# A change to a kernel

A Trainium2 kernel in raw Bass. Each change is traced through the code before it is run; then its result is given, and at the end why.

## The inputs

The reference program's inputs, by name, type and shape:

~~~text
x: float32 [128, 32, 256]
ctx_1024: float32 [128, 257, 256]
L0_xattn_Wq: float32 [256, 256]
L0_xattn_bq: float32 [256]
L0_xattn_Wk: float32 [256, 256]
L0_xattn_bk: float32 [256]
L0_xattn_Wv: float32 [256, 256]
L0_xattn_bv: float32 [256]
L0_attn_Wq: float32 [128, 256]
L0_attn_bq: float32 [128]
L0_attn_Wk: float32 [128, 256]
L0_attn_bk: float32 [128]
L0_attn_Wv: float32 [128, 256]
L0_attn_bv: float32 [128]
L0_attn_Wo: float32 [256, 128]
L0_attn_bo: float32 [256]
L0_ffn_w1: float32 [1024, 256]
L0_ffn_w2: float32 [256, 1024]
L1_xattn_wq: float32 [16, 16, 16]
L1_xattn_bq: float32 [16, 16]
L1_xattn_wk: float32 [16, 16, 16]
L1_xattn_bk: float32 [16, 16]
L1_xattn_wv: float32 [16, 16, 16]
L1_xattn_bv: float32 [16, 16]
L1_xattn_wo: float32 [256, 256]
L1_xattn_bo: float32 [256]
L1_attn_Wq: float32 [256, 256]
L1_attn_bq: float32 [256]
L1_attn_Wk: float32 [256, 256]
L1_attn_bk: float32 [256]
L1_attn_Wv: float32 [256, 256]
L1_attn_bv: float32 [256]
L1_ffn_router_w: float32 [8, 256]
L1_ffn_w1: float32 [8, 256, 1024]
L1_ffn_w2: float32 [8, 1024, 256]
~~~

## The kernel

This version passes the check below. Parts that the changes do not touch are left out, as marked.

~~~python
from contextlib import ExitStack
import numpy as np
import concourse.bass as bass
from concourse import mybir
F32 = mybir.dt.float32
BF16 = mybir.dt.bfloat16
U32 = mybir.dt.uint32
I32 = mybir.dt.int32
ALU = mybir.AluOpType
ACT = mybir.ActivationFunctionType
AX = mybir.AxisListType.X
P = 128
S = 32
# ... lines 14 to 72 left out
        ps = top.enter_context(nc.psum_tensor("ps", [P, 8, 512], F32))
# ... lines 74 to 134 left out
        self.both = sb("rt_both", [P, GROUP, EXP])
# ... lines 136 to 385 left out
def stack_phase(nc, first, t_in, const, logits, ps, constants, consts_loaded, zero, contexts, w2, w2_in, table, table_in, tab_i, places, places_in, rt,
# ... lines 387 to 467 left out
    fold_in, first_in = sem("first_fold_weights_loaded"), sem("first_weights_loaded")
# ... lines 469 to 473 left out
    su_mm, su_cp = sem("setup_product"), sem("setup_copied")
    SU_CP, SU_Q = 7, 11
    su_q = sem("weights_quantised_step")
# ... lines 477 to 757 left out
    with nc.Block() as block:
        @block.sync
        def _(sp):
# ... lines 761 to 767 left out
            def load_batch(t, m, b):
                sp.dma_start(cT[m][:, b], t_in["cT"][t, :, b]).then_inc(c_in[m], 16)
                sp.dma_start(cn[m][:, b], t_in["cn"][t, :, b]).then_inc(c_in[m], 16)
                if b == NB - 1:
                    sp.dma_start(lastk[m], t_in["lastk"][t].rearrange("p (b d) -> p b d", b=NB)).then_inc(c_in[m], 16)
            def load_context(t, m):
                sp.dma_start(cT[m], t_in["cT"][t]).then_inc(c_in[m], 16)
                sp.dma_start(cn[m], t_in["cn"][t]).then_inc(c_in[m], 16)
                sp.dma_start(lastk[m], t_in["lastk"][t].rearrange("p (b d) -> p b d", b=NB)).then_inc(c_in[m], 16)
            def next_x(t):
                if t + RING < tiles:
                    W(sp, dve_s["cross0"], t, "x")
                    load_x(t + RING, t % RING)
            def next_batch(t, b):
                if t + RING < tiles:
                    W(sp, o1_ok, t, b + 1)
                    load_batch(t + RING, t % RING, b)
                elif b == NB - 1 and t < tiles - 1:
                    load_w2(t)
            save_x, save_norm, load_w2, saved = sync_steps(sp)
            def first_places():
                sp.wait_ge(rt.tab_ok, 2)
                sp.wait_ge(table_in, IN_FIRST * GROUP * TOPK * 16)
                sp.dma_start(places[0][:], table.rearrange("(p c) w -> p c w", c=ROW)[:, 0:EXP * tiles + 1, :]).then_inc(places_in[0], 16)
            def first_up_weights():
                e = sp.value_load(tab_i[0][0:1, bass.ds(0, 1)], min_val=0, max_val=EXP - 1)
                sp.dma_start(first.w1[:], t_in["m_w1"][e]).then_inc(first.w1_in[0], 16)
            def slot(s):
                if s == tiles - 2:
                    first_places()
                    first_up_weights()
                at(s, next_batch, 0)
                at(s, next_batch, 1)
                at(s + 3, next_x)
                at(s, next_batch, 2)
                at(s, next_batch, 3)
                at(s - 2, save_norm)
                at(s - 1, save_x)
            load_x(0, 0)
            sp.dma_start(full["x0_Wv"][:], t_in["x0_Wv"].rearrange("(h p) d -> p h d", p=P)).then_inc(first_in, 16)
            sp.dma_start(rows["x0_bv"][:], t_in["x0_bv"].partition_broadcast(P)).then_inc(first_in, 16)
            load_context(0, 0)
            for t in range(1, RING):
                load_x(t, t)
            for n, buf in a0_qkv.items():
                sp.dma_start(buf[:], t_in[n].rearrange("(h p) d -> p h d", p=P)).then_inc(wload, 16)
            sp.dma_start(a0_woT[:], t_in["a0_woT"]).then_inc(wload, 16)
            for n, buf in a0_col.items():
                sp.dma_start(buf[:], t_in[n]).then_inc(wload, 16)
            for n in ROWS[1:]:
                sp.dma_start(rows[n][:], t_in[n].partition_broadcast(P)).then_inc(wload, 16)
            sp.dma_start(full["a1_Wv"][:], t_in["a1_Wv"].rearrange("(h p) d -> p h d", p=P)).then_inc(wload, 16)
            sp.dma_start(router[:], t_in["router"].rearrange("(h p) e -> p h e", p=P)).then_inc(wload, 16)
            for t in range(1, RING):
                load_context(t, t)
            sp.wait_ge(zero_ok, 1)
            sp.dma_start(out[tiles], zero[:]).then_inc(zeroed, 16)
            sp.dma_start(xnorm[tiles], zero[:]).then_inc(zeroed, 16)
            sp.dma_start(entries[:], t_in["c_entries"]).then_inc(entries_in, 16)
            sp.dma_start(table.rearrange("(p c) w -> p c w", c=ROW)[:, 0:EXP * tiles + 1, :], t_in["c_table"]).then_inc(table_ok, 16)
            for s in SLOTS:
                slot(s)
            sp.wait_ge(zeroed, 32)
            for q in (0, 1):
                sp.wait_ge(x_saved[q], 16 + 16 * ((tiles - 2 - q + 1) // 2))
                sp.wait_ge(n_saved[q], 16 + 16 * ((tiles - 3 - q + 1) // 2))
        @block.tensor
        def _(pe):
            mm = nc.tensor.matmul
            tr = nc.tensor.transpose
            pe.wait_ge(zero_ok, 1)
            def keep_busy(n):
                for _ in range(n):
                    mm(ps[:, 3, 0:D], zero[:, 0:P], zero[:], start=True, stop=True)
            keep_busy(10)
            pe.wait_ge(fold_in, 48)
            for h in range(H):
                for k in range(H):
                    mm(ps[:, h, 0:D], setup_w["x0_Wq_T"][:, k, h * P:(h + 1) * P], setup_w["x0_Wk_T"][:, k, :], start=k == 0, stop=k == H - 1)
            for h in range(H):
# ... lines 848 to 854 stand in the diff
                pe.wait_ge(su_q, 3)
                mm(ps[:, 2, 2 * D - 2:2 * D], const["ones"][:], fw_abs[:], start=True, stop=True).then_inc(su_mm, 1)
            def setup_folds():
                pe.wait_ge(setup_in, 16 * NS)
# ... lines 859 to 864 stand in the diff
                    for h in range(H):
                        mm(ps[h * HS:(h + 1) * HS, 3, j * D:(j + 1) * D], bd["x1_wv"][:, h, j * OWN:(j + 1) * OWN], setup_w["x1_woT"][:, h, :], start=True, stop=True)
                for h in range(H):
                    mm(ps[:, 0, h:1 + h], bd["x1_wk"][:, h, :], cols["x1_bq"][:, h:h + 1], start=True, stop=True)
                for h in range(H):
                    for k in range(H):
                        mm(ps[:, 0, 8 + h:9 + h], setup_w["a1_Wk_T"][:, k, h * P:(h + 1) * P], cols["a1_bq"][:, k:k + 1], start=k == 0, stop=k == H - 1)
                pe.wait_ge(su_cp, 1)
                for k in range(H):
                    t = mm(ps[:, 1, 0:D], bv_rep[:, k, :], setup_w["x1_woT"][:, k, :], start=k == 0, stop=k == H - 1)
                t.then_inc(su_mm, 1)
            product, product_in_halves, route_counts, W_counts, s1_out, s1_norm_T, s1_q, s1_v_scores, s1_values, ro_norm_T, ro_logits = tensor_steps(pe)
            def c0_norm_T(t):
                W(pe, norm_s["cross0"], t, "norm")
                W_bank(pe, (t - 4, (o1_ok, 3)), (t - 2, (act_s["ffn"], "gelu0")), (t - 1, (act_s["cross0"], "q")))
                for h in range(H):
                    i = tr(bank(B["c0_norm_T"])[:, h * P:(h + 1) * P], xn["cross0"][:, h * P:(h + 1) * P], ident[:])
                i.then_inc(pe_s["cross0"].handle, 1)
            def c0_q(t):
                if t == 0:
                    keep_busy(3)
                W(pe, act_s["cross0"], t, "normT")
                for h in range(H):
                    i = product(bank(B["c0_q"])[:, h * P:(h + 1) * P], [(x0_A[:, k, h * P:(h + 1) * P], xnT["cross0"][:, k, :]) for k in range(H)])
                i.then_inc(pe_s["cross0"].handle, 1)
            def c0_scores(t):
                if t == 0:
                    keep_busy(1)
                m = t % RING
                W(pe, act_s["cross0"], t, "q")
                W_counts(t - 5)
                W_bank(pe, (t - 5, (dve_s["self1"], "x5")), (t - 2, (act_s["ffn"], "gelu1")), (t - 1, (act_s["cross0"], "probs")))
                pe.wait_ge(c_in[m], (t - m) // RING * C_IN + C_FIRST)
                for k in range(H):
# ... lines 899 to 906 stand in the diff
                W(pe, act_s["cross0"], t, "probs")
                W_bank(pe, (t - 3, (o1_ok, 1)), (t - 1, (dve_s["self0"], "masked")))
                for k in range(KT):
                    i = tr(bank(B["c0_probs_T"])[:, k * P:(k + 1) * P], prob["cross0"][:, k * P:(k + 1) * P], ident[:])
                i.then_inc(pe_s["cross0"].handle, 1)
            def c0_values(t):
                if t == 0:
                    keep_busy(1)
                W(pe, act_s["cross0"], t, "probsT")
                for k in range(KT):
# ... lines 917 to 922 stand in the diff
                W(pe, dve_s["cross0"], t, "att")
                for h in range(H):
                    i = tr(bank(B["c0_att_T"])[:, h * P:(h + 1) * P], att[:, h * P:(h + 1) * P], ident[:])
                i.then_inc(pe_s["cross0"].handle, 1)
            def c0_out(t):
                if t == 0:
                    keep_busy(1)
                W(pe, act_s["cross0"], t, "attT")
                product_in_halves(bank(B["c0_out"])[:, 0:D], [(attT["cross0"][:, k, :], full["x0_Wv"][:, k, :]) for k in range(H)]).then_inc(pe_s["cross0"].handle, 1)
                if t == 0:
                    setup_folds()
            def s0_norm_T(t):
                W(pe, norm_s["self0"], t, "norm")
                W_bank(pe, (t - 3, (o1_ok, 4)))
                for h in range(H):
                    i = tr(bank(B["s0_norm_T"])[:, h * P:(h + 1) * P], xn["self0"][:, h * P:(h + 1) * P], ident[:])
                i.then_inc(pe_s["self0"].handle, 1)
            def s0_qkv(t):
                if t == 0:
                    pe.wait_ge(wload, 16 * NW)
                W(pe, act_s["self0"], t, "normT")
                b = bank(B["s0_qkv"])
                for n, w in enumerate(("a0_Wq_T", "a0_Wk_T")):
                    product(b[:, n * P:(n + 1) * P], [(a0_qkv[w][:, k, :], xnT["self0"][:, k, :]) for k in range(H)])
                product(b[:, 2 * P:3 * P], [(xnT["self0"][:, k, :], a0_qkv["a0_Wv_T"][:, k, :]) for k in range(H)]).then_inc(pe_s["self0"].handle, 1)
            def s0_scores(t):
                W(pe, act_s["self0"], t, "qkv")
                for b in range(NB):
                    i = mm(bank(B["s0_scores"])[b * S:(b + 1) * S, 0:S], qT["self0"][:, 0, b * S:(b + 1) * S], kT[:, 0, b * S:(b + 1) * S], start=True, stop=True)
                i.then_inc(pe_s["self0"].handle, 1)
            def s0_values(t):
                W(pe, dve_s["self0"], t, "probsT")
                W_bank(pe, (t - 6, (dve_s["router"], "logits")), (t - 3, (dve_s["self1_in"], "x")), (t - 1, (dve_s["self0"], "x")))
                mm(bank(B["s0_values"])[:, 0:P], val["self0"][:, 0:HD], probT["self0"][:, 0, :], start=True, stop=True).then_inc(pe_s["self0"].handle, 1)
            def s0_out(t):
                W(pe, act_s["self0"], t, "attT")
                mm(bank(B["s0_out"])[:, 0:D], attT["self0"][:, 0, :], a0_woT[:], start=True, stop=True).then_inc(pe_s["self0"].handle, 1)
            def ff_in_T(t):
                W(pe, dve_s["ffn_in"], t, "quant")
                W_counts(t - 3)
                W_bank(pe, (t - 1, (act_s["query1"], "q")), (t + 1, (act_s["cross0"], "probs")))
                dst = bank(B["ff_in_T"]).bitcast(BF16)
                for h in range(H):
                    i = tr(dst[:, h * P:(h + 1) * P], xq[:, h * P:(h + 1) * P], identb[:])
                i.then_inc(pe_s["ffn_in"].handle, 1)
            def ff_up0(t):
                if t == 0:
                    pe.wait_ge(su_q, SU_Q)
                W(pe, act_s["ffn_in"], t, "inT")
                W_bank(pe, (t - 5, (act_s["router"], "normT")), (t - 2, (o1_ok, 2)), (t - 1, (dve_s["ffn"], "x")), (t + 1, (act_s["cross0"], "q")))
                product(bank(B["ff_up0"]), [(xqT[:, k, :], fw[0][:, k, 0:FF // 2]) for k in range(H)]).then_inc(pe_s["ffn"].handle, 1)
            def ff_up1(t):
                product(bank(B["ff_up1"]), [(xqT[:, k, :], fw[0][:, k, FF // 2:FF]) for k in range(H)]).then_inc(pe_s["ffn"].handle, 1)
            def ff_hidden_T(t):
                W(pe, dve_s["ffn"], t, "quant")
                W_bank(pe, (t + 2, (act_s["cross0"], "q")), (t - 2, (o1_ok, 3)))
                dst = bank(B["ff_hidden_T"]).bitcast(BF16)
                for k in range(FK):
                    i = tr(dst[:, k * P:(k + 1) * P], hq[:, k * P:(k + 1) * P], identb[:])
                i.then_inc(pe_s["ffn"].handle, 1)
            def ff_down(t):
                W(pe, act_s["ffn"], t, "hiddenT")
                product(bank(B["ff_down"])[:, 0:D], [(hqT[:, k, :], fw[1][:, k, :]) for k in range(FK)]).then_inc(pe_s["ffn"].handle, 1)
            def q1_norm_T(t):
                W(pe, norm_s["query1"], t, "norm")
                W_counts(t - 2)
                if t + 2 >= tiles:
                    W_bank(pe, (t - 3, (dve_s["self1"], "x5")))
                for h in range(H):
                    i = tr(bank(B["q1_norm_T"])[:, h * P:(h + 1) * P], xn["query1"][:, h * P:(h + 1) * P], ident[:])
                i.then_inc(pe_s["query1"].handle, 1)
            def q1_q(t):
                if t == 0:
                    pe.wait_ge(su_cp, SU_CP)
                W(pe, act_s["query1"], t, "normT")
                for h in range(H):
                    i = mm(bank(B["q1_q"])[:, h * P:(h + 1) * P], x1_B[:, h, :], xnT["query1"][:, h, :], start=True, stop=True)
                i.then_inc(pe_s["query1"].handle, 1)
            def unit_scores(t, u):
                if u == 0:
                    W(pe, blocks_s, t, "blocks")
                last = unit_before(t, u, 1)
                W_if(pe, last[0], t1_ok, 2 * last[1] + 2)
                for r in range(RG):
                    for h in range(H):
                        i = mm(ps[h * HS:(h + 1) * HS, r, 0:KEYS], qblk[t % 2][r * GD:(r + 1) * GD, h, u, :, :].rearrange("p e q -> p (e q)"),
                               cT[t % RING][r * GD:(r + 1) * GD, u, h, :], start=True, stop=True)
                i.then_inc(s1_ps.handle, 1)
            def unit_probs_T(t, u, j):
                W(pe, e1_ok, t, RG * u + 2 * j + 2)
                for r in (2 * j, 2 * j + 1):
                    for n in range(KT):
                        i = tr(ps[:, r, n * P:(n + 1) * P], p1[u % 2][:, r, n * P:(n + 1) * P], ident[:])
                i.then_inc(t1_ps.handle, 1)
            def values_of(t, u, b):
                if t == tiles - 1 and u == NB - 1:
                    W(pe, t1_ok, t, 2 * u + 2)
                for r in range(RG):
                    for n in range(KT):
                        for head in range(H * HG):
                            column = head // HG * (P // DH) + r * HG + head % HG
                            rows_of = slice(head * S, (head + 1) * S)
                            i = mm(b[rows_of, r * DH1:(r + 1) * DH1], p1T[u % 2][:, r, n, rows_of], cn_heads[t % RING][:, u, n, column, :], start=n == 0, stop=n == KT - 1)
                i.then_inc(v1_ps.handle, 1)
            def unit_values(t, u):
                if u == 0:
                    W_bank(pe, (t + 2, (dve_s["self0"], "masked")), (t - 1, (o1_ok, 4)))
                if u == 1:
                    W_bank(pe, (t + 1, (dve_s["ffn"], "x")), (t - 1, (o1_ok, 3)))
                if u == 2:
                    W_bank(pe, (t + 2, (act_s["ffn"], "gelu0")), (t - 3, (act_s["router"], "normT")))
                if u == 3:
                    W_bank(pe, (t + 3, (dve_s["cross0"], "x")), (t, (o1_ok, 1)))
                values_of(t, u, bank(B[f"V{u}"]))
            def slot(s):
                at(s, unit_probs_T, 1, 1)
                at(s + 1, ff_hidden_T)
                at(s - 4, ro_logits)
                at(s + 2, s0_scores)
                at(s, unit_scores, 2)
                at(s + 3, c0_scores)
                at(s, unit_values, 0)
                at(s + 1, ff_down)
                at(s, unit_probs_T, 2, 0)
                route_counts(s - 1)
                at(s + 3, c0_probs_T)
                at(s + 2, s0_values)
                at(s, unit_probs_T, 2, 1)
                at(s + 2, s0_out)
                at(s, unit_scores, 3)
                at(s + 1, q1_norm_T)
                at(s + 3, c0_values)
                at(s, unit_values, 1)
                at(s + 1, q1_q)
                at(s - 1, s1_norm_T)
                at(s + 3, c0_att_T)
                at(s - 3, ro_norm_T)
                at(s, unit_probs_T, 3, 0)
                at(s, unit_probs_T, 3, 1)
                at(s + 3, c0_out)
                at(s + 2, ff_in_T)
                at(s - 1, s1_q)
                at(s + 2, ff_up0)
                at(s + 2, ff_up1)
                at(s + 1, unit_scores, 0)
                at(s, unit_values, 2)
                at(s, unit_values, 3)
                at(s - 1, s1_v_scores)
                at(s + 4, c0_norm_T)
                at(s + 1, unit_probs_T, 0, 0)
                at(s + 3, s0_norm_T)
                at(s + 1, unit_probs_T, 0, 1)
                at(s + 4, c0_q)
                at(s + 1, unit_scores, 1)
                at(s + 3, s0_qkv)
                at(s, s1_out)
                at(s - 1, s1_values)
                at(s + 1, unit_probs_T, 1, 0)
            for s in SLOTS:
                slot(s)
# ... lines 1083 to 1088 stand in the diff
                nc.scalar.dma_start(cols[n][:], t_in[n]).then_inc(setup_in, 16)
            for n in SETUP[2:]:
                nc.scalar.dma_start(setup_w[n], t_in[n].rearrange("(h p) d -> p h d", p=P)).then_inc(setup_in, 16)
            for n, buf in bd.items():
                nc.scalar.dma_start(buf, t_in[n]).then_inc(setup_in, 16)
            act.wait_ge(su_first, FIRST)
            def c0_norm_T(t):
                W(act, pe_s["cross0"], t, "normT")
                A(xnT["cross0"][:], halves(bank(B["c0_norm_T"])), ACT.Copy).then_inc(act_s["cross0"].handle, 1)
            def c0_q(t):
                W(act, pe_s["cross0"], t, "q")
                for h in range(H):
                    i = A(qT["cross0"][:, h, :], halves(bank(B["c0_q"]))[:, h, :], ACT.Identity, bias=x0_c[:, h:h + 1])
                i.then_inc(act_s["cross0"].handle, 1)
            def c0_probs(t):
                W(act, dve_s["cross0"], t, "max")
                A(prob["cross0"][:], bank(B["c0_scores"])[:, 0:KEYS], ACT.Exp, bias=nmax["cross0"][:], accum_out=rsum["cross0"][:]).then_inc(act_s["cross0"].handle, 1)
            def c0_probs_T(t):
                W(act, pe_s["cross0"], t, "probsT")
                A(probT["cross0"][:], halves(bank(B["c0_probs_T"])), ACT.Copy).then_inc(act_s["cross0"].handle, 1)
            def c0_att_T(t):
                W(act, pe_s["cross0"], t, "attT")
                A(attT["cross0"][:], halves(bank(B["c0_att_T"])), ACT.Copy).then_inc(act_s["cross0"].handle, 1)
            def s0_norm_T(t):
                W(act, pe_s["self0"], t, "normT")
                A(xnT["self0"][:], halves(bank(B["s0_norm_T"])), ACT.Copy).then_inc(act_s["self0"].handle, 1)
            def s0_qkv(t):
                if t == 0:
                    act.wait_ge(wload, 16 * NW)
                W(act, pe_s["self0"], t, "qkv")
                b = bank(B["s0_qkv"])
                A(qT["self0"][:, 0, :], b[:, 0:P], ACT.Identity, bias=a0_col["a0_bq"][:])
                A(kT[:, 0, :], b[:, P:2 * P], ACT.Identity, bias=a0_col["a0_bk"][:])
                A(val["self0"][:, 0:HD], b[:, 2 * P:3 * P], ACT.Copy).then_inc(act_s["self0"].handle, 1)
            def s0_probs(t):
                W(act, dve_s["self0"], t, "max")
                A(prob["self0"][:], masked["self0"][:], ACT.Exp, bias=nmax["self0"][:], accum_out=rsum["self0"][:]).then_inc(act_s["self0"].handle, 1)
            def s0_values(t):
                W(act, pe_s["self0"], t, "values")
                A(attT["self0"][:, 0, :], bank(B["s0_values"])[:, 0:P], ACT.Identity, bias=a0_col["a0_bv"][:]).then_inc(act_s["self0"].handle, 1)
            def ff_in_T(t):
                W(act, pe_s["ffn_in"], t, "inT")
                A(xqT[:].rearrange("p h t -> p (h t)"), bank(B["ff_in_T"]).bitcast(BF16)[:, 0:H * P], ACT.Copy).then_inc(act_s["ffn_in"].handle, 1)
            def ff_gelu0(t):
                W(act, pe_s["ffn"], t, "up0")
                W(act, dve_s["ffn_in"], t, "dequant")
                A(hid[:, 0:FF // 2], bank(B["ff_up0"]), ACT.Gelu, scale=dq[:, 0:1]).then_inc(act_s["ffn"].handle, 1)
            def ff_gelu1(t):
                W(act, pe_s["ffn"], t, "up1")
                A(hid[:, FF // 2:FF], bank(B["ff_up1"]), ACT.Gelu, scale=dq[:, 0:1]).then_inc(act_s["ffn"].handle, 1)
            def exp_table(t):
                A(exp_ready[:], const["row"][:], ACT.Exp, scale=0.0)
            def ff_hidden_T(t):
                W(act, pe_s["ffn"], t, "hiddenT")
                A(hqT[:].rearrange("p k t -> p (k t)"), bank(B["ff_hidden_T"]).bitcast(BF16), ACT.Copy).then_inc(act_s["ffn"].handle, 1)
            def q1_norm_T(t):
                W(act, pe_s["query1"], t, "normT")
                A(xnT["query1"][:], halves(bank(B["q1_norm_T"])), ACT.Copy).then_inc(act_s["query1"].handle, 1)
            def q1_q(t):
                if t == 0:
                    act.wait_ge(su_cp, SU_CP)
                W(act, pe_s["query1"], t, "q")
                for h in range(H):
                    i = A(qT["query1"][:, h, :], halves(bank(B["q1_q"]))[:, h, :], ACT.Identity, bias=x1_c[:, h:h + 1])
                i.then_inc(act_s["query1"].handle, 1)
            def unit_probs(t, u, r):
                if r == 0:
                    last = unit_before(t, u, 2)
                    W_if(act, last[0], lv_ok, last[1] + 1)
                W(act, m1_ok, t, 2 * u + r // 2 + 1)
                A(p1[u % 2][:, r, :], ps[:, r, 0:KEYS], ACT.Exp, bias=nmax1[u % 2][:, r:r + 1]).then_inc(e1_ok.handle, 1)
            def unit_probs_T(t, u, j):
                W(act, t1_ps, t, 2 * u + j + 1)
                A(p1T[u % 2][:, 2 * j:2 * j + 2].rearrange("p r k t -> p r (k t)"), ps[:, 2 * j:2 * j + 2, 0:KT * P], ACT.Copy).then_inc(t1_ok.handle, 1)
            s1_norm_T, s1_v, s1_probs, ro_norm_T = scalar_steps(act)
            def second_exp(g):
                W(act, routed, g, "second")
                A(rt.gate_exp[:], rt.second[:], ACT.Exp).then_inc(rt.exp_ok, 1)
            def route_exp(s):
                g = group_at(s, 1)
# ... lines 1169 to 1288 left out
            def slot(s):
                at(s + 1, unit_scaled, 1)
                at(s + 2, q1_blocks)
                at(s + 1, unit_last, 3)
                at(s + 4, s0_rstd)
                at(s + 4, s0_bias)
                at(s + 1, unit_scaled, 2)
                at(s + 1, unit_scaled, 3)
                scatter_behind(s, s + 1, 3)
                at(s + 2, unit_last, 0)
                at(s + 2, q1_bias)
                at(s, s1_bias)
                at(s - 1, ro_rstd)
                if s == tiles - 3:
                    first_gather(0)
                at(s + 5, c0_bias)
                at(s + 2, unit_last, 1)
                at(s + 1, s1_rstd)
                at(s + 2, unit_scaled, 0)
                scatter_behind(s, s + 2, 0)
                if s == tiles - 3:
                    first_gather(1)
                at(s + 3, q1_rstd)
                at(s + 6, c0_rstd)
                at(s + 4, ff_rstd)
                at(s + 2, unit_last, 2)
            for s in SLOTS:
                slot(s)
        @block.vector
        def _(dve):
            v_ = nc.vector
            dve.wait_ge(su_mm, 1)
            v_.tensor_copy(x0_A[:], ps[:, 0:2, 0:D]).then_inc(su_first, 1)
            v_.tensor_copy(x0_c[:], ps[:, 5, 0:H]).then_inc(su_first, 1)
            dve.wait_ge(first_in, 32)
            v_.tensor_scalar(rows["x0_bv"][:], rows["x0_bv"][:], float(D) ** -0.5, None, ALU.mult).then_inc(su_first, 1)
            v_.tensor_scalar(full["x0_Wv"][:], full["x0_Wv"][:], float(D) ** -0.5, None, ALU.mult).then_inc(su_first, 1)
            def setup_sizes():
                dve.wait_ge(consts_loaded, 16)
                v_.tensor_copy(identb[:], ident[:]).then_inc(su_q, 1)
                dve.wait_ge(fw_in, 32)
                for n in (0, 1):
                    v_.tensor_reduce(fw_abs[:, n:n + 1], fw_raw[n], AX, ALU.add, apply_absolute_value=True).then_inc(su_q, 1)
            def setup_scales():
                dve.wait_ge(su_mm, 2)
                v_.tensor_scalar(fw_scale[:], ps[:, 2, 2 * D - 2:2 * D], 1.0 / (D * FF), EPS, ALU.mult, ALU.max).then_inc(su_q, 1)
                dve.wait_ge(su_q, 4)
                v_.reciprocal(fw_inv[:], fw_scale[:]).then_inc(su_q, 1)
                dve.wait_ge(su_q, 5)
                for n in (0, 1):
                    v_.tensor_scalar(fw_raw[n], fw_raw[n], fw_inv[:, n:n + 1], MAGIC, ALU.mult, ALU.add).then_inc(su_q, 1)
            def setup_rounded():
                dve.wait_ge(su_q, 7)
                for n in (0, 1):
                    v_.tensor_scalar(fw_raw[n], fw_raw[n], MAGIC, 1.0, ALU.subtract, ALU.min).then_inc(su_q, 1)
            def setup_bias_rows():
                dve.wait_ge(setup_in, 16 * NS)
                for h in range(H):
                    t = v_.tensor_copy(bv_rep[:, h, :], cols["x1_bv"][:, h:h + 1].to_broadcast([P, P]))
                t.then_inc(su_cp, 1)
            def setup_clipped():
                dve.wait_ge(su_q, 9)
                v_.tensor_scalar(fw[0][:].rearrange("p h f -> p (h f)"), fw_raw[0], -1.0, None, ALU.max).then_inc(su_q, 1)
                v_.tensor_scalar(fw[1][:].rearrange("p k d -> p (k d)"), fw_raw[1], -1.0, None, ALU.max).then_inc(su_q, 1)
            def setup_folds():
                dve.wait_ge(su_mm, 3)
                v_.tensor_copy(a1_A[:], ps[:, 0:2, D:2 * D]).then_inc(su_cp, 1)
                v_.tensor_copy(x1_B[:], halves(ps[:, 2, :])).then_inc(su_cp, 1)
                v_.tensor_copy(x1_W[:], ps[:, 3, :].rearrange("p (j d) -> p j d", j=2)).then_inc(su_cp, 1)
                v_.tensor_copy(x1_c[:], ps[:, 0, 0:H]).then_inc(su_cp, 1)
                v_.tensor_copy(a1_c[:], ps[:, 0, 8:8 + H]).then_inc(su_cp, 1)
                dve.wait_ge(wload, 16 * NW)
                v_.tensor_tensor(rows["x1_bo"][:], ps[:, 1, 0:D], rows["x1_bo"][:], ALU.add).then_inc(su_cp, 1)
            for q in (0, 1):
                dve.sem_inc(x_saved[q], 16)
                dve.sem_inc(n_saved[q], 16)
            moments, normalise, masked_max, inverse_sum, unit_own, unit_inverse, unit_turned, s1_x, s1_moments, s1_norm, s1_qT, s1_masked, in_blocks, s1_turned, s1_inv, s1_x5, ro_moments, ro_norm, ro_logits = vector_steps(dve)
            def c0_moments(t):
                m = t % RING
                dve.wait_ge(x_in[m], (t - m) * (32 // RING) + 32)
# ... lines 1369 to 1387 stand in the diff
                W(dve, bias_s["cross0"], t, "x_bias")
                W(dve, dve_s["cross0"], t, "inv")
                v_.scalar_tensor_tensor(x1[t % 2][:], bank(B["c0_out"])[:, 0:D], rinv["cross0"][:], xb["cross0"][:], ALU.mult, ALU.add).then_inc(dve_s["cross0"].handle, 1)
                if t == 0:
                    setup_bias_rows()
            def s0_moments(t):
                W(dve, dve_s["cross0"], t, "x")
                moments("self0", t, x1[t % 2][:])
            def s0_norm(t):
                normalise("self0", t, x1[t % 2][:], xn["self0"][:])
                if t == 0:
                    setup_clipped()
            def s0_masked(t):
                W(dve, pe_s["self0"], t, "scores")
                masked_max("self0", t, bank(B["s0_scores"])[:, 0:S], float(HD) ** -0.5, const["causal"])
            def s0_scaled(t):
                inverse_sum("self0", t)
                W(dve, dve_s["self0"], t, "inv")
                v_.scalar_tensor_tensor(in_blocks(spread[:]), prob["self0"][:].unsqueeze(1).broadcast_to([P, NB, S]), rinv["self0"][:], in_blocks(const["blocks"]), ALU.mult, ALU.mult).then_inc(dve_s["self0"].handle, 1)
                W(dve, dve_s["self0"], t, "scaled")
                v_.transpose(probT["self0"][:, 0, :], spread[:]).then_inc(dve_s["self0"].handle, 1)
                if t == 0:
                    setup_folds()
            def s0_x(t):
                W(dve, pe_s["self0"], t, "out")
                W(dve, bias_s["self0"], t, "x_bias")
                v_.tensor_tensor(x2[t % 2][:], bank(B["s0_out"])[:, 0:D], xb["self0"][:], ALU.add).then_inc(dve_s["self0"].handle, 1)
            def ff_moments(t):
                W(dve, dve_s["self0"], t, "x")
                moments("ffn_in", t, x2[t % 2][:])
            def row_scale(part, t, n, src):
                d, c = dve_s[part], slice(n, n + 1)
                v_.tensor_reduce(am[:, c], src[:], AX, ALU.max, apply_absolute_value=True).then_inc(d.handle, 1)
                W(dve, d, t, "absmax")
                v_.tensor_scalar(am[:, c], am[:, c], EPS, 1.0 / 127.0, ALU.max, ALU.mult).then_inc(d.handle, 1)
                W(dve, d, t, "clip")
                v_.reciprocal(qs[:, c], am[:, c]).then_inc(d.handle, 1)
                v_.tensor_scalar(dq[:, c], am[:, c], fw_scale[:, c], None, ALU.mult).then_inc(d.handle, 1)
            def quantise(part, t, n, src, rounded, q):
                d = dve_s[part]
                W(dve, d, t, "qscale")
                v_.tensor_scalar(rounded[:], src[:], qs[:, n:n + 1], MAGIC, ALU.mult, ALU.add).then_inc(d.handle, 1)
                W(dve, d, t, "rounded")
                v_.tensor_scalar(q[:], rounded[:], MAGIC, 127.0, ALU.subtract, ALU.min).then_inc(d.handle, 1)
            def ff_norm(t):
                normalise("ffn_in", t, x2[t % 2][:], xn["ffn_in"][:])
            def ff_quantise_in(t):
                if t == 0:
                    dve.wait_ge(su_q, SU_Q)
                W(dve, norm_s["ffn_in"], t, "norm")
                row_scale("ffn_in", t, 0, xn["ffn_in"])
                quantise("ffn_in", t, 0, xn["ffn_in"], xr, xq)
            def ff_hidden_scale(t):
                W(dve, act_s["ffn"], t, "gelu1")
                row_scale("ffn", t, 1, hid)
            def ff_quantise_hidden(t):
                quantise("ffn", t, 1, hid, hid, hq)
            def ff_x(t):
                W(dve, pe_s["ffn"], t, "down")
                W(dve, dve_s["ffn"], t, "dequant")
                W_if(dve, t - 1, bias_s["query1"], "x_bias")
                v_.scalar_tensor_tensor(x3[:], bank(B["ff_down"])[:, 0:D], dq[:, 1:2], x2[t % 2][:], ALU.mult, ALU.add).then_inc(dve_s["ffn"].handle, 1)
            def q1_moments(t):
                W(dve, dve_s["ffn"], t, "x")
                moments("query1", t, x3[:])
            def q1_norm(t):
                normalise("query1", t, x3[:], xn["query1"][:])
            def unit_max(t, u, j):
                if j == 0:
                    W(dve, s1_ps, t, u + 1)
                v_.tensor_reduce(nmax1[u % 2][:, 2 * j:2 * j + 2], ps[:, 2 * j:2 * j + 2, 0:KEYS], AX, ALU.max, negate=True).then_inc(m1_ok.handle, 1)
            RoutingOnVector(nc, dve, rt, const, cap, None).clear()
            rv = RoutingOnVector(nc, dve, rt, const, cap, lambda g: bank(B["rw"]), dve_s["router"])
            first_table = rv.block_table(0, 0, IN_FIRST * GROUP)
            def routing(s, j):
                first_turn = [rv.best, rv.shifted, rv.first_key, rv.first_top, rv.first_hot, rv.rest, rv.second, rv.second_key]
                second_turn = [rv.second_rank, rv.second_top, rv.second_hot, rv.run_0, rv.run_1, rv.run_2, rv.run_3, None]
                third_turn = [rv.sum, rv.share, rv.where, rv.second_share, rv.held, rv.kept, rv.both, rv.gate]
                fourth_turn = [rv.both_columns, rv.address, rv.address_sum, rv.whole, rv.column, rv.column_f, rv.place, None]
                for turn, steps in enumerate((first_turn, second_turn, third_turn, fourth_turn)):
# ... lines 1468 to 2002 left out
~~~

## The check

Each version is built for the chip and then run in the instruction-level simulator with its race detector on. The run must end, and the outputs must be finite and agree with the reference within bounds. A version can fail by a data race, a semaphore race, a deadlock, NaN or inf, wrong values, a read of memory that it has not written, or a refusal by the build. The simulator fills memory that was never written with NaN and refuses most reads of bytes that still belong to an earlier tile. The race detector takes semaphore waits and drains, with what follows from them, as order. Queue order serves between TensorE's matmuls and transposes, except in the row-tile case below; on another engine it does not order a compute instruction's write after an earlier compute instruction's read, whatever the distance. It also counts as data races, when nothing orders them, two engines on one PSUM bank and 32-partition quadrant, reads included; two matmuls from different row tiles of one tiling mode into one bank and quadrant; and two Pool instructions in which different Q7 cores both read or both write the same 16 partitions, the cores being counted from each operand's start partition. A wait on an engine's compute instruction covers its earlier compute instructions. Most reads of SBUF or PSUM bytes last written under another tensor's name are refused, padding included.

## Change 1, to the kernel above

~~~diff
--- before.py
+++ after.py
@@ -848,7 +848,7 @@
                 for k in range(H):
                     t = mm(ps[:, 5, h:h + 1], setup_w["x0_Wk_T"][:, k, h * P:(h + 1) * P], cols["x0_bq"][:, k:k + 1], start=k == 0, stop=k == H - 1)
             t.then_inc(su_mm, 1)
-            keep_busy(13)
+            keep_busy(3)
             pe.wait_ge(consts_loaded, 16)
             pe.wait_ge(su_first, FIRST)
             def setup_scales():
@@ -859,6 +859,7 @@
                 for h in range(H):
                     for k in range(H):
                         mm(ps[:, h, D:2 * D], setup_w["a1_Wq_T"][:, k, h * P:(h + 1) * P], setup_w["a1_Wk_T"][:, k, :], start=k == 0, stop=k == H - 1)
+                pe.wait_ge(su_q, 4)
                 for h in range(H):
                     mm(ps[:, 2, h * P:(h + 1) * P], bd["x1_wq"][:, h, :], bd["x1_wk"][:, h, :], start=True, stop=True)
                 for j in (0, 1):
@@ -899,8 +900,6 @@
                     for b in range(NB):
                         i = mm(bank(B["c0_scores"])[b * S:(b + 1) * S, 0:KEYS], qT["cross0"][:, k, b * S:(b + 1) * S], cT[m][:, b, k, :], start=k == 0, stop=k == H - 1)
                 i.then_inc(pe_s["cross0"].handle, 1)
-                if t == 0:
-                    setup_scales()
             def c0_probs_T(t):
                 if t == 0:
                     keep_busy(1)
@@ -917,6 +916,8 @@
                     for b in range(NB):
                         i = mm(bank(B["c0_values"])[b * S:(b + 1) * S, 0:D], probT["cross0"][:, k, b * S:(b + 1) * S], cn_heads[t % RING][:, b, k, :, 0:DH], start=k == 0, stop=k == KT - 1)
                 i.then_inc(pe_s["cross0"].handle, 1)
+                if t == 0:
+                    setup_scales()
             def c0_att_T(t):
                 if t == 0:
                     keep_busy(1)
@@ -1083,6 +1084,7 @@
         @block.scalar
         def _(act):
             A = nc.scalar.activation
+            act.wait_ge(first_in, 32)
             nc.scalar.dma_start(fw_raw[0].rearrange("p (h f) -> p h f", h=H), t_in["f1"].rearrange("(h p) f -> p h f", p=P)).then_inc(fw_in, 16)
             nc.scalar.dma_start(fw_raw[1].rearrange("p (k d) -> p k d", k=FK), t_in["f2"].rearrange("(k p) d -> p k d", p=P)).then_inc(fw_in, 16)
             for n in COLS:
@@ -1369,19 +1371,18 @@
                 moments("cross0", t, xin[m][:])
             def c0_norm(t):
                 normalise("cross0", t, xin[t % RING][:], xn["cross0"][:])
-                if t == 0:
-                    setup_sizes()
             def c0_max(t):
                 W(dve, pe_s["cross0"], t, "scores")
                 v_.tensor_reduce(nmax["cross0"][:], bank(B["c0_scores"])[:, 0:KEYS], AX, ALU.max, negate=True).then_inc(dve_s["cross0"].handle, 1)
             def c0_inv(t):
                 inverse_sum("cross0", t)
                 if t == 0:
-                    setup_scales()
+                    setup_sizes()
             def c0_att(t):
                 W(dve, pe_s["cross0"], t, "values")
                 v_.scalar_tensor_tensor(att[:], lastq[t % RING][:], prob["cross0"][:, KEYS - 1:KEYS], bank(B["c0_values"])[:, 0:D], ALU.mult, ALU.add).then_inc(dve_s["cross0"].handle, 1)
                 if t == 0:
+                    setup_scales()
                     setup_rounded()
             def c0_x(t):
                 W(dve, pe_s["cross0"], t, "out")
~~~

### Trace

1. The diff, hunk by hunk.
- PE: `keep_busy(13)` becomes `keep_busy(3)`, dummy matmuls into bank 3.
- PE `setup_folds`: `pe.wait_ge(su_q, 4)` added before the writes to bank 2.
- PE `setup_scales()` (bank 2, columns 2D-2:2D, `su_mm`) leaves `c0_scores(0)` and enters `c0_values(0)`.
- ACT: `act.wait_ge(first_in, 32)` added before its setup DMAs.
- DVE: `setup_sizes()` moves from `c0_norm(0)` to `c0_inv(0)`; `setup_scales()` moves from `c0_inv(0)` to `c0_att(0)`, ahead of `setup_rounded()`.

2. `keep_busy(3)` carries no semaphore. Bank 3 gets fewer writes at the same queue position, and the two waits behind it stay.

3. Does the ACT wait block for ever? SP issues `x0_Wv` and `x0_bv`, 16 each, right after `load_x(0, 0)` with no printed wait in front: 32 is the full count of `first_in`. The three `fold_in` loads are not among the ACT lines printed (those raise `fw_in` and `setup_in`); their issuer is left out. Even on ACT they would only be delayed.

4. The `su_q` count in DVE order: `identb` copy 1, two reduces 3, `fw_scale` 4, reciprocal 5, two scalings 7, rounding 9, clipping 11. This equals `SU_Q` = 11. Only DVE increments, and the order sizes, scales, rounded, clipped is kept provided `c0_inv(0)` precedes `c0_att(0)` and that precedes `s0_norm(0)`. The DVE `slot` order is left out. `su_mm` stays 1 (first folds), 2 (`setup_scales`), 3 (`setup_folds`), since `c0_values` precedes `c0_out` in the PE slot.

5. Is there a cycle at t = 0? PE issues values(0), then waits `su_q >= 3`. DVE reaches 3 in `c0_inv(0)`, which needs `rsum` from ACT's probs(0), `consts_loaded` and `fw_in` 32; none depends on values(0) or later PE work. DVE `c0_att(0)` waits "values", writes `att`, increments, and only then waits `su_mm >= 2`. PE's scale matmul sits before `c0_att_T(0)` and needs nothing from `att`. If DVE ran `c0_att` before `c0_inv`, `su_mm >= 2` would wait on `su_q >= 3` behind it, a cycle; the old code needed only sizes in `c0_norm`. The definitions run inv, att, x, and scores, max, probs, inv is the data chain, but the deciding line is unprinted.

6. `pe.wait_ge(su_q, 4)` in `setup_folds` is met in `c0_att(0)`, after `su_mm` 2, which PE has already raised. It orders the DVE read `ps[:, 2, 2 * D - 2:2 * D]` before `mm(ps[:, 2, h * P:(h + 1) * P], ...)`. With `ps[:, h, D:2 * D]` filling a 512-column bank, D = 256 and H = 2, so the matmuls ahead of the wait touch banks 0 and 1 only.

7. Other users of bank 2 between the scale matmul and its read. The Trainium skill, "PSUM — Partial Sum Buffer", states that two engines on one bank and quadrant collide even at disjoint columns. PE steps in that window at slot s = -3: `c0_att_T(0)` and `c0_out(0)`, in banks `B["c0_att_T"]` and `B["c0_out"]`; the table `B` is left out. The passing code bounds it: `setup_folds` writes banks 0 to 3 straight after `c0_out(0)` with no wait on DVE's read of `B["c0_out"]`, so that bank is above 3. `unit_scores` writes banks 0 to 3 (`r` up to 3) with waits only on `blocks_s` and `t1_ok`, while the named banks are guarded by `W_bank`, which points to all `B` banks lying in 4 to 7. `keep_busy(1)` writes bank 3. `c0_norm_T(1)` and `c0_q(1)` follow `setup_folds` in PE order.

8. Same-engine neighbours on DVE. `fw_abs` is written by the reduces and read by PE behind `su_q >= 3`. `fw_raw` is read by those reduces and overwritten by `tensor_scalar(fw_raw[n], ...)` behind `dve.wait_ge(su_q, 5)`, which covers increments 2 and 3. `setup_rounded` now follows directly, and its `wait_ge(su_q, 7)` orders it behind both scalings. `fw_scale` to reciprocal has wait 4. `identb` is first read in `ff_in_T(0)`, behind DVE's "quant", later on the DVE queue and behind `su_q >= 11`.

9. Waits that moved with the blocks. DVE's `consts_loaded` wait now comes after `c0_norm(0)` and `c0_max(0)` instead of at the end of `c0_norm(0)`; `c0_max` reads only PSUM behind "scores", and PE waited `consts_loaded` before that product, so the order follows through. `inverse_sum` is unprinted but likewise downstream. PE's `su_q >= 3` no longer stands before `c0_probs_T(0)` and `c0_values(0)`; these read `prob`, `ident`, `probT`, `cn_heads`, guarded by "probs", `consts_loaded`, "probsT" and `c_in`. DVE's `su_mm >= 2` no longer precedes the `att` write, which has its own wait on "values".

10. Trips t ≥ 1 run none of the moved blocks, and no per-tile count changes.

11. No printed line yields a fault. The riskiest access is the later DVE read of bank 2 against the fold writes, closed by `pe.wait_ge(su_q, 4)`. Open points are the DVE slot order and `B`. The forecast is a pass.

Verdict before the run: it passes the check (chance of passing: 82 in 100).

### Result

The version passed the check.

## Why change 1 passed

A near version failed with a data race:

~~~text
PsumBankConflict: PSUM bank conflict (core 0): PE WRITE(ps) and the earlier DVE READ(ps) both use PSUM bank 2, partitions 0-31, and nothing orders them: the earlier instruction is DVE instruction #23 and engine PE is only synchronized with DVE instructions through #22.
[cut]
~~~

From that version to this one:

~~~diff
--- before.py
+++ after.py
@@ -860,4 +860,5 @@
                     for k in range(H):
                         mm(ps[:, h, D:2 * D], setup_w["a1_Wq_T"][:, k, h * P:(h + 1) * P], setup_w["a1_Wk_T"][:, k, :], start=k == 0, stop=k == H - 1)
+                pe.wait_ge(su_q, 4)
                 for h in range(H):
                     mm(ps[:, 2, h * P:(h + 1) * P], bd["x1_wq"][:, h, :], bd["x1_wk"][:, h, :], start=True, stop=True)
~~~

The weakest place is PSUM bank 2. DVE's `setup_scales` reads `ps[:, 2, 2 * D - 2:2 * D]`, and PE's `setup_folds` later writes `ps[:, 2, h * P:(h + 1) * P]`.

In the old code that read stood in `c0_inv(0)`, ahead of the "att" increment in DVE's queue (the slot order is not printed, but `setup_rounded` in `c0_att(0)` waits for `su_q` 7, which only `setup_scales` in `c0_inv(0)` could bring, so the passing kernel fixes this order). PE waits on "att" in `c0_att_T(0)`, and a wait on a compute instruction covers that engine's earlier compute instructions. The change puts the read right behind the `att` instruction, so that wait stops one instruction short.

The near version's message fits: a PE write and an earlier DVE read share bank 2, the read is DVE instruction #23, and PE is synchronized only through #22. These are the `fw_scale` instruction and the `att` write: PE has already waited on "att", and the added wait reaches just one DVE instruction further.

`pe.wait_ge(su_q, 4)` closes the gap. The `identb` copy gives 1, the two reduces give 3, and the `fw_scale` instruction gives 4.

The deciding rule is in the message and in the Trainium skill, "PSUM — Partial Sum Buffer": two engines on one bank and quadrant collide even at disjoint columns. With D = 256, as the trace derived, the read covers columns 510:512 and the writes 0:256, so no byte is shared. Neither version was run on a chip.

The trace in hindsight. The forecast was right. Step 6 decided it: it tied `pe.wait_ge(su_q, 4)` to the DVE read of bank 2 and the fold writes, the pair that the near version's message names. It did not say that the "att" wait had given this order before the move. One clause of step 5 is false: the old code needed more than sizes in `c0_norm`. Its `setup_rounded` in `c0_att(0)` waited for `su_q` 7 from `setup_scales` in `c0_inv(0)`, so the order inv before att, which steps 4, 5 and 11 left open, already followed from the passing kernel. 

Steps 3, 4, 5 and 9 rested on left-out lines: the issuer of the `fold_in` loads, the DVE slot order, `inverse_sum`. Step 7 inferred the table `B` from the passing code. The pass settles two doubts for the simulator: no cycle forms between `su_mm` 2 and `su_q` 3, and `c0_att_T(0)` and `c0_out(0)` raise no conflict with the bank 2 read.

To carry over. When a PSUM read is moved later in an engine's queue, find the wait that ordered it before the next matmul into that bank, and check whether the read now stands behind the increment that this wait sees. Compare by bank and quadrant, not by column.
